# A change to a kernel

A Trainium2 kernel in raw Bass. Each change is traced through the code before it is run; then its result is given, and at the end why.

## The inputs

From the reference program:

~~~python
kernel_name = 'mk_xattn_ffn_d1_seqx_r8_4abb95'
~~~

The reference program's inputs, by name, type and shape:

~~~text
x: float32 [8, 128, 256]
ctx_2048: float32 [8, 128, 256]
L0_xattn_ssm_kernel: float32 [16, 256]
L0_xattn_D: float32 [16]
L0_ffn_router_w: float32 [16, 256]
L0_ffn_router_bias: float32 [16]
L0_ffn_expert_gate_w: float32 [16, 128, 256]
L0_ffn_expert_up_w: float32 [16, 128, 256]
L0_ffn_expert_down_w: float32 [16, 256, 128]
L0_ffn_shared_gate_w: float32 [128, 256]
L0_ffn_shared_up_w: float32 [128, 256]
L0_ffn_shared_down_w: float32 [256, 128]
~~~

## The kernel

This version passes the check below. Parts that the changes do not touch are left out, as marked.

~~~python
from contextlib import ExitStack
import concourse.bass as bass
from concourse import mybir
from concourse.alu_op_type import AluOpType as ALU
F32 = mybir.dt.float32
F32R = mybir.dt.float32r
ACT = mybir.ActivationFunctionType
AX_X = mybir.AxisListType.X
P = 128
B = 8
L = 256
CH = L // P
HEADS = 16
HD = 8
PAIRS = HD * (HD + 1) // 2
E = 16
TOPK = 4
F = 128
WE = 6 * P
GU = 4 * P
GROUPS = [4, 4]
NG = len(GROUPS)
NBM = max(GROUPS)
B0 = [sum(GROUPS[:g]) for g in range(NG)]
STEPS = E + 1
HB = 4
BLOCKS = HEADS // HB
POOL_TERMS = 3
WARM_UP = 37
KVJ = 2
KV0 = 4
BC = HB * HD
ROWS = (STEPS - 2) // 3
LOOP_E = 3
AFTER = 2 + LOOP_E * BLOCKS
RING = 3
NTM = NBM * P
TOKEN_HALVES = (slice(0, NTM // 2), slice(NTM // 2, NTM))
R_LAST = (NG * STEPS - 1) % RING
EPS = 1e-5
SENT = -3.0e38
TAKEN = -1.0e38
SCW = E + TOPK
PAIR_AT = [sum(HD - e for e in range(d)) for d in range(HD)]
def build(nc, kpad, dskip, d_rows, ctx_t, x_nat, x_t, w_all, router_t, bias_rows, out_t):
    with ExitStack() as ctx:
        def sb(name, shape, dt=F32):
            return ctx.enter_context(nc.sbuf_tensor(name, shape, dt))
        def sem(name):
            return ctx.enter_context(nc.semaphore(name))
# ... lines 51 to 57 left out
        W = NBM * CH * PAIRS
        ZW = NBM * CH * BC
        kv = sb("kv", [P, 2, HB, W])
        Y = sb("Y", [P, 2, HB, W])
        Z = sb("Z", [P, 2, HD, ZW])
# ... lines 63 to 68 left out
        hlo = sb("hlo", [P, 2, CH, NTM], F32R)
# ... lines 70 to 100 left out
        acc = [ctx.enter_context(nc.psum_tensor(f"acc{c}", [P, 512], F32)) for c in range(CH)]
        G = ctx.enter_context(nc.psum_tensor("G", [P, 512], F32))
        U = ctx.enter_context(nc.psum_tensor("U", [P, 512], F32))
        CB = ctx.enter_context(nc.psum_tensor("CB", [P, 512], F32))
        C = [ctx.enter_context(nc.psum_tensor(f"C{i}", [P, 512], F32)) for i in range(3)]
        cw_dram = nc.dram_tensor("combine_rows", (NG, E, NTM), F32, kind="Internal")
        toep_dram = nc.dram_tensor("toep_rows", (HEADS, P + L), F32, kind="Internal")
# ... lines 108 to 152 left out
        s_hh = sem("h_hi")
        s_hl = sem("h_lo")
# ... lines 155 to 184 left out
        def gsl(g):
            return slice(B0[g] * CH, (B0[g] + GROUPS[g]) * CH)
        def lncols(i):
            return (4 * i, NBM) if i < 2 else (6 + i, 1) if i < 6 else (12, NBM)
        def wcols(s, first, n):
            return wraw[:, bass.ds(s * WE + first, n)]
        def toeplitz_rows(rows, h0, h1):
            return bass.AP(rows.tensor, rows.offset + h0 * (P + L) + 1, [[1, P], [P + L, h1 - h0], [1, L]])
        toep_h = toep[:, :].rearrange("p (h l) -> p h l", h=HEADS)
        d_diag = Z[:, 1, 0:2, :].rearrange("p e (h n) -> p (e h) n", n=P)
        def conv_bank(h):
            return (C[0], C[1], C[2], CB)[h]
        def routed_bank(g):
            return G if g else C[1]
        def routed_up_bank(g):
            return U if g else C[0]
        def idle_bank(h):
            return (CB, U)[h % 2]
        def xn_bank(k):
            return (G, U, C[1], C[2])[k]
        def x1_row(b):
            return C[b // 2][:, (b % 2) * L:(b % 2 + 1) * L]
        CW0 = 2 * E
        cw_rows = xnat[CW0:CW0 + E, B - 2:B, :].rearrange("p b l -> p (b l)")
        def cw_all(r):
            return xnat[:, 2 * r:2 * r + 2, :].rearrange("p b l -> p (b l)")
        x1_first = x1T[:, gsl(0), :].rearrange("p (k c) n -> p k c n", c=CH)
        def result_part(t, g, c):
            return t[:, gsl(g), :].rearrange("p (a c) n -> p c a n", c=CH)[:, c]
        def query_half(g, a):
            return qT[:, gsl(g), :].rearrange("p (a c) n -> p a (c n)", a=2)[:, a, :]
        TERMS = [(d, d, 0, d) for d in range(HD)] + [(d, HD - d, d, 0) for d in range(1, HD)]
        def terms(tt, g, k, buf, first, last):
            y = Y[:, buf].rearrange("p h (c n) -> p h c n", n=PAIRS)
            q = qT[:, gsl(g), bass.ds(k * BC, BC)].rearrange("p c (h i) -> p h c i", i=HD)
            z = Z[:, buf].rearrange("p e (c h j) -> p e h c j", h=HB, j=HD)
            for d, e, qi, zj in TERMS[first:last]:
                ins = tt(z[:, e, :, :, zj:zj + HD - d], y[:, :, :, PAIR_AT[d]:PAIR_AT[d] + HD - d],
                         q[:, :, :, qi:qi + HD - d], ALU.mult)
            return ins
# ... lines 225 to 241 left out
            def combine_row(g, e, r):
                row = cw_dram.ap()[g, bass.ds(e, 1), :].to_broadcast([P, NTM])
                sp.dma_start(cw_all(r), row).then_inc(s_cw[r], 16)
# ... lines 245 to 269 left out
            def rsqrt(i):
                pool.wait_ge(s_var, i + 1)
                c, n = lncols(i)
                tt(rstd[:, c:c + n], veps[:, c:c + n], mhalf[:, 0:n], ALU.pow).then_inc(s_rstd, 1)
            def kv_block(g, k, buf, first=0, last=HD):
                x = ctxT[:, gsl(g), bass.ds(k * BC, BC)].rearrange("p c (h i) -> p h c i", i=HD)
                dst = kv[:, buf, :, :].rearrange("p h (c n) -> p h c n", n=PAIRS)
                for d in range(first, last):
                    ins = tt(dst[:, :, :, PAIR_AT[d]:PAIR_AT[d] + HD - d], x[:, :, :, 0:HD - d],
                             x[:, :, :, d:HD], ALU.mult)
                if last == HD:
                    ins.then_inc(s_kv, 1)
            def pool_terms(k):
                pool.wait_ge(s_y, HB * (k + 1))
                if k >= 2:
                    pool.wait_ge(s_xsum, k - 1)
                terms(tt, 0, k, k % 2, HD, HD + POOL_TERMS).then_inc(s_pterms, 1)
            def add_half(k):
                pool.wait_ge(s_terms, k + 1)
                pool.wait_ge(s_pterms, k)
                z = Z[:, k % 2]
                tt(z[:, 0:2, :], z[:, 0:2, :], z[:, 4:6, :], ALU.add).then_inc(s_zp, 1)
            def gate_up_lo(n, r, s):
                pool.wait_ge(s_wgh, n + 1)
                tt(wlo[:, r, 0:GU], wcols(s, 0, GU), whi[:, r, 0:GU].bitcast(F32), ALU.subtract).then_inc(s_wgl, 1)
            def act_lo(g, n, r):
                pool.wait_ge(s_ah, n + 1)
                nt = GROUPS[g] * P
                tt(alo[:, r, 0:nt], av[:, r, 0:nt], ahi[:, r, 0:nt].bitcast(F32), ALU.subtract).then_inc(s_al, 1)
# ... lines 299 to 342 left out
                def lo_parts(n, n_at, s):
                    gate_up_lo(n + 2, (n_at + 2) % RING, s + 2)
                    act_lo(g, n, n_at % RING)
                def turn(k, rest, first):
                    for j in range(LOOP_E):
                        n = n0 + 2 + j
                        lo_parts(k * LOOP_E + n, n, k * LOOP_E + (2 + j))
                        if rest and j == 0:
                            kv_block(g + 1, k + 1, 0, first=KVJ)
                        if first and j == 2:
                            pool.wait_ge(s_conv, k * HB + HB * (BLOCKS + 2))
                            kv_block(g + 1, k + 2, 0, last=KVJ)
# ... lines 355 to 372 left out
            def normalise(i, dst, src):
                act.wait_ge(s_nb, i + 1)
                c, n = lncols(i)
                for b in range(n):
                    ins = nc.scalar.activation(dst(b), src(b), ACT.Identity, bias=nbias[:, c + b:c + b + 1],
                                               scale=rstd[:, c + b:c + b + 1])
                ins.then_inc(s_norm, 1)
            def query_rows(g):
                act.wait_ge(s_x[g], 16)
                act.wait_ge(s_nb, g + 1)
                if g:
                    act.wait_ge(s_qtp, 2 * g)
                c, n = lncols(g)
                for b in range(n):
                    ins = nc.scalar.activation(hn[:, b, :], xnat[:, B0[g] + b, :], ACT.Identity,
                                               bias=nbias[:, c + b:c + b + 1], scale=rstd[:, c + b:c + b + 1])
                    if b % 2:
                        ins.then_inc(s_qn, 1)
            def queries(g):
                act.wait_ge(s_qtp, 2 * g + 1)
                ins = nc.scalar.copy(query_half(g, 0), acc[0][:, :])
                if g:
                    act.wait_ge(s_qtp, 2 * g + 2)
                    ins = nc.scalar.copy(query_half(g, 1), acc[1][:, :])
                ins.then_inc(s_q, 1)
            def evacuate(g, k, buf, bank, first=0, last=HB):
                for h in range(first, last):
                    act.wait_ge(s_conv, k * HB + (HB * BLOCKS * g + h + 1))
                    nc.scalar.copy(Y[:, buf, h, :], bank(h)[:, 0:W]).then_inc(s_y, 1)
            def squares(g, k, buf):
                x = ctxT[:, gsl(g), k * BC:(k + 1) * BC].rearrange("p c (h i) -> p h c i", i=HD)
                dst = kv[:, buf, :, :].rearrange("p h (c n) -> p h c n", n=PAIRS)
                nc.scalar.activation(dst[:, :, :, 0:HD], x, ACT.Square).then_inc(s_sq, 1)
            def gate_up_hi(r, s):
                nc.scalar.copy(whi[:, r, 0:GU], wcols(s, 0, GU)).then_inc(s_wgh, 1)
            def down_hi(r, s):
                nc.scalar.copy(whi[:, r, GU:WE], wcols(s, GU, WE - GU)).then_inc(s_wdh, 1)
            def silu(g, n, bank=G):
                act.wait_ge(s_g, n + 1)
                nt = GROUPS[g] * P
                nc.scalar.activation(sg[:, 0:nt], bank[:, 0:nt], ACT.Silu).then_inc(s_silu, 1)
            def act_hi(g, n, r):
                act.wait_ge(s_a, n + 1)
                nt = GROUPS[g] * P
                nc.scalar.copy(ahi[:, r, 0:nt], av[:, r, 0:nt]).then_inc(s_ah, 1)
            def x1_block(k):
                act.wait_ge(s_xsum, k + 1)
                nc.scalar.copy(x1_first[:, k], xn_bank(k)[:, L:2 * L].rearrange("p (c n) -> p c n", c=CH)).then_inc(s_x1f, 1)
            def norm_block(k):
                normalise(2 + k, lambda b: hn[:, 0, :], lambda b: xn_bank(k)[:, 0:L])
            def h_hi_block(k):
                act.wait_ge(s_htp, k + 1)
                nc.scalar.copy(hhi[:, 0, :, k * P:(k + 1) * P],
                               acc[k % 2][:, 0:L].rearrange("p (c n) -> p c n", c=CH)).then_inc(s_hh, 1)
            def scores(g):
                if g:
                    act.wait_ge(s_lsum, g)
                    src = logits[:, :, :]
                else:
                    act.wait_ge(s_lg, 1)
                    src = C[0][:, 0:NBM * E].rearrange("p (b e) -> p b e", e=E)
                nc.scalar.activation(score[:, :, :], src, ACT.Sigmoid).then_inc(s_sc, 1)
            def combine_in_place(g):
                act.wait_ge(s_ctp, g + 1)
                if g:
                    act.wait_ge(s_cst, 16 * g)
                nc.scalar.copy(cw_rows, C[2][CW0:CW0 + E, :]).then_inc(s_cwt, 1)
                nc.scalar.copy(combT[:, :], C[2][:, :]).then_inc(s_comb, 1)
            act.dma_start(dcol[:, :], d_rows).then_inc(s_dcol, 16)
            act.dma_start(krow[:, :], kpad).then_inc(s_k, 16)
            act.dma_start(drow[:, :], dskip).then_inc(s_k, 16)
            act.dma_start(rraw[:, :], router_t).then_inc(s_router, 16)
            act.dma_start(bias[:, :], bias_rows).then_inc(s_bias, 16)
            act.wait_ge(s_const, 1)
            nc.scalar.copy(act_scratch[:, :], mhalf[:, :])
            act.wait_ge(s_ctx[0], 16)
            squares(0, 0, 0)
            squares(0, 1, 1)
            query_rows(0)
            act.wait_ge(s_router, 16)
            nc.scalar.copy(router_w[:, :, 0:E], rraw[:, :].rearrange("p (c e) -> p c e", c=CH)).then_inc(s_rhi, 1)
            queries(0)
            evacuate(0, 0, 0, conv_bank)
            squares(0, 2, 0)
            query_rows(1)
            evacuate(0, 1, 1, conv_bank)
            squares(0, 3, 1)
            queries(1)
            act.wait_ge(s_terms, 1)
            evacuate(0, 2, 0, conv_bank, 0, 2)
            x1_block(0)
            evacuate(0, 2, 0, conv_bank, 2)
            act.wait_ge(s_ctx[1], 16)
            squares(1, 0, 0)
            act.wait_ge(s_terms, 2)
            act.wait_ge(s_pterms, 1)
            evacuate(0, 3, 1, conv_bank, 0, 2)
            norm_block(0)
            x1_block(1)
            evacuate(0, 3, 1, conv_bank, 2)
            h_hi_block(0)
            act.wait_ge(s_w[0], 16)
            gate_up_hi(0, 0)
            down_hi(0, 0)
            norm_block(1)
            x1_block(2)
            h_hi_block(1)
            act.wait_ge(s_terms, 3)
            act.wait_ge(s_pterms, 2)
            evacuate(1, 0, 0, idle_bank, 0, 2)
            norm_block(2)
            evacuate(1, 0, 0, idle_bank, 2)
            h_hi_block(2)
            act.wait_ge(s_w[1], 16)
            gate_up_hi(1, 1)
            norm_block(3)
            h_hi_block(3)
            scores(0)
            for g in range(NG):
                n0 = g * STEPS
                nxt = g + 1 < NG
                silu(g, n0)
                gate_up_hi((n0 + 2) % RING, 2)
                down_hi((n0 + 1) % RING, 1)
                act_hi(g, n0, n0 % RING)
                silu(g, n0 + 1, routed_bank(g))
                combine_in_place(g)
                if g == 0:
                    act.wait_ge(s_w[2], 16)
                    act.wait_ge(s_toep, 16)
                def turn(k, conv):
                    for j in range(LOOP_E):
                        n = n0 + 2 + j
                        silu(g, k * LOOP_E + n)
                        gate_up_hi((n + 2) % RING, k * LOOP_E + (4 + j))
                        down_hi((n + 1) % RING, k * LOOP_E + (3 + j))
                        if conv and j == 2:
                            act.wait_ge(s_terms, k + (BLOCKS * (g + 1) + 1))
                            evacuate(g + 1, k + 1, 0, conv_bank)
                        act_hi(g, k * LOOP_E + n, n % RING)
                        if conv and j == 0:
                            nc.scalar.copy(toep_w[:, :, :].rearrange("p h l -> p (h l)"),
                                           toep[:, bass.ds(k * HB * L + HB * L, HB * L)]).then_inc(s_tw, 1)
                gate_up_hi((n0 + 3) % RING, 3)
                down_hi((n0 + 2) % RING, 2)
                act_hi(g, n0 + 1, (n0 + 1) % RING)
                with act.Fori(0, BLOCKS - 1) as k:
                    turn(k, nxt)
                turn(BLOCKS - 1, False)
                for s in range(AFTER, STEPS):
                    n = n0 + s
                    silu(g, n)
                    if s + 2 < STEPS or nxt:
                        gate_up_hi((n + 2) % RING, (s + 2) % STEPS)
                    if s + 1 < STEPS or nxt:
                        down_hi((n + 1) % RING, (s + 1) % STEPS)
                    if s + 1 < STEPS or nxt:
                        act_hi(g, n, n % RING)
                    if nxt and s == 14:
                        normalise(6, lambda b: hn[:, b, :], x1_row)
                    if nxt and s == 15:
                        act.wait_ge(s_htp, BLOCKS + 1)
                        nc.scalar.copy(hhi[:, 1, 0, :], C[2][:, :]).then_inc(s_hh, 1)
                        nc.scalar.copy(hhi[:, 1, 1, :], C[0][:, :]).then_inc(s_hh, 1)
                if nxt:
                    scores(g + 1)
            for i, t in enumerate(TOKEN_HALVES):
                act.wait_ge(s_a_last, i + 1)
                nc.scalar.copy(ahi[:, R_LAST, t], av[:, R_LAST, t]).then_inc(s_ah_last, 1)
        @block.vector
        def _(dve):
            tt = nc.vector.tensor_tensor
            chain = [0]
            def link(ins):
                chain[0] += 1
                ins.then_inc(s_chain, 1)
                dve.wait_ge(s_chain, chain[0])
            def statistics(i, rows):
                c, n = lncols(i)
                for b in range(n):
                    ins = nc.vector.bn_stats(stats[:, b, :], rows(b))
                link(ins)
                for b in range(n):
                    ins = nc.vector.bn_aggr(mv[:, c + b, :], stats[:, b, :])
                link(ins)
                nc.vector.tensor_scalar(veps[:, c:c + n], mv[:, c:c + n, 1], EPS, None,
                                        ALU.add).then_inc(s_var, 1)
            def did(ins):
                chain[0] += 1
                ins.then_inc(s_chain, 1)
                return chain[0]
            def norm_bias(i):
                dve.wait_ge(s_rstd, i + 1)
                c, n = lncols(i)
                nc.vector.scalar_tensor_tensor(out=nbias[:, c:c + n], in0=mv[:, c:c + n, 0], scalar=-1.0,
                                               in1=rstd[:, c:c + n], op0=ALU.mult, op1=ALU.mult).then_inc(s_nb, 1)
            def add_to_x(g, k, buf):
                z = Z[:, buf, 0, :].rearrange("p (b c n) -> p b c n", c=CH, n=BC)
                if g == 0:
                    x = x1_first[:, k].rearrange("p c (b n) -> p c b n", n=BC)
                    z = z.rearrange("p b c n -> p c b n")
                else:
                    x = x1T[:, gsl(g), bass.ds(k * BC, BC)].rearrange("p (b c) n -> p b c n", c=CH)
                tt(x, x, z, ALU.add).then_inc(s_x1, 1)
            def first_terms(k):
                dve.wait_ge(s_y, HB * (k + 1))
                if k >= 2:
                    dve.wait_ge(s_xsum, k - 1)
                if k == 0:
                    ins = terms(tt, 0, k, k % 2, 0, len(TERMS))
                else:
                    terms(tt, 0, k, k % 2, 0, HD)
                    ins = terms(tt, 0, k, k % 2, HD + POOL_TERMS, len(TERMS))
                ins.then_inc(s_terms, 1)
            def first_block(k):
                z = Z[:, k % 2]
                c, _ = lncols(2 + k - 1)
                if k < BLOCKS:
                    first_terms(k)
                if k >= 1:
                    dve.wait_ge(s_xn, k)
                    seen = did(nc.vector.bn_stats(stats[:, 0, :], xn_bank(k - 1)[:, 0:L]))
                if 2 <= k < BLOCKS:
                    h_lo_block(k - 2)
                if k >= 1:
                    dve.wait_ge(s_chain, seen)
                    seen = did(nc.vector.bn_aggr(mv[:, c, :], stats[:, 0, :]))
                if k < BLOCKS:
                    dve.wait_ge(s_terms, k + 1)
                    if k == 0:
                        four = did(tt(z[:, 0:4, :], z[:, 0:4, :], z[:, 4:8, :], ALU.add))
                    else:
                        dve.wait_ge(s_pterms, k)
                        four = did(tt(z[:, 2:4, :], z[:, 2:4, :], z[:, 6:8, :], ALU.add))
                if k >= 1:
                    dve.wait_ge(s_chain, seen)
                    nc.vector.tensor_scalar(veps[:, c:c + 1], mv[:, c:c + 1, 1], EPS, None, ALU.add).then_inc(s_var, 1)
                if k < BLOCKS:
                    if k >= 1:
                        dve.wait_ge(s_zp, k)
                    dve.wait_ge(s_chain, four)
                    tt(z[:, 0:2, :], z[:, 0:2, :], z[:, 2:4, :], ALU.add).then_inc(s_two, 1)
                if k == BLOCKS:
                    h_lo_block(k - 2)
                if k >= 1:
                    norm_bias(2 + k - 1)
                if k == BLOCKS - 1:
                    dve.wait_ge(s_two, BLOCKS)
                    link(tt(z[:, 0, :], z[:, 0, :], z[:, 1, :], ALU.add))
                    add_to_x(0, k, k % 2)
            def next_terms(g, k, first, last):
                return terms(tt, g, k, 0, first, last)
            def next_sums(g, k):
                z = Z[:, 0]
                for i, half in enumerate((4, 2, 1)):
                    if i == 0:
                        dve.wait_ge(s_terms, k + (BLOCKS * g + 1))
                    else:
                        dve.wait_ge(s_sum, 3 * k + (3 * BLOCKS * (g - 1) + i))
                    tt(z[:, 0:half, :], z[:, 0:half, :], z[:, half:2 * half, :], ALU.add).then_inc(s_sum, 1)
                dve.wait_ge(s_sum, 3 * k + (3 * BLOCKS * (g - 1) + 3))
                add_to_x(g, k, 0)
            def down_lo(n, r, s):
                dve.wait_ge(s_wdh, n + 1)
                tt(wlo[:, r, GU:WE], wcols(s, GU, WE - GU), whi[:, r, GU:WE].bitcast(F32),
                   ALU.subtract).then_inc(s_wdl, 1)
            def activations(g, n, r, at, uses=None, last=False, up_bank=U):
                nt = GROUPS[g] * P
                dve.wait_ge(s_silu, n + 1)
                gate = sg
                if at is not None:
                    if uses is None:
                        dve.wait_ge(s_spr, g + 1)
                        weights = CB[:, 0:nt]
                    else:
                        dve.wait_ge(s_cw[r], uses)
                        weights = cw_all(r)[:, 0:nt]
                    tt(tw[:, 0:nt], sg[:, 0:nt], weights, ALU.mult).then_inc(s_t, 1)
                    dve.wait_ge(s_t, at + 1)
                    gate = tw
                dve.wait_ge(s_u, n + 1)
                if last:
                    for t in TOKEN_HALVES:
                        tt(av[:, r, t], gate[:, t], up_bank[:, t], ALU.mult).then_inc(s_a_last, 1)
                else:
                    tt(av[:, r, 0:nt], gate[:, 0:nt], up_bank[:, 0:nt], ALU.mult).then_inc(s_a, 1)
            def loaded(g, s):
                return 16 * (ROWS * g + (s - 2) // RING + 1)
            def h_lo_block(k):
                dve.wait_ge(s_hh, k + 1)
                tt(hlo[:, 0, :, k * P:(k + 1) * P], acc[k % 2][:, 0:L].rearrange("p (c n) -> p c n", c=CH),
                   hhi[:, 0, :, k * P:(k + 1) * P].bitcast(F32), ALU.subtract).then_inc(s_hl, 1)
            def sum_logits(g, bank):
                dve.wait_ge(s_lg, g + 1)
                parts = bank[:, 0:NBM * 2 * E].rearrange("p (b i e) -> p b i e", i=2, e=E)
                link(nc.vector.tensor_copy(logits[:, :, :], parts[:, :, 0, :]))
                tt(logits[:, :, :], logits[:, :, :], parts[:, :, 1, :], ALU.add).then_inc(s_lsum, 1)
            def combine(g):
                n = GROUPS[g]
                dve.wait_ge(s_sc, g + 1)
                dve.wait_ge(s_cinit, 2)
                link(tt(choice[:, 0:n, 0:E], score[:, 0:n, :],
                        bias[:, :].unsqueeze(1).to_broadcast([P, n, E]), ALU.add))
                for b in range(n):
                    ins = nc.vector.max(top[:, b, :], choice[:, b, 0:E])
                link(ins)
                link(nc.vector.memset(top[:, 0:n, TOPK:8], SENT))
                for b in range(n):
                    ins = nc.vector.match_replace(out=left[:, b, :], in_to_replace=top[:, b, :],
                                                  in_values=choice[:, b, :], imm_value=TAKEN)
                link(ins)
                link(tt(chosen[:, 0:n, :], choice[:, 0:n, 0:E], left[:, 0:n, 0:E], ALU.not_equal))
                link(tt(wts[:, 0:n, :], score[:, 0:n, :], chosen[:, 0:n, :], ALU.mult))
                summed = did(nc.vector.tensor_reduce(tot[:, 0:n], wts[:, 0:n, :], AX_X, ALU.add))
                activations(g, g * STEPS, g * STEPS % RING, None)
                dve.wait_ge(s_chain, summed)
                link(nc.vector.tensor_scalar(tot[:, 0:n], tot[:, 0:n], 1e-20, None, ALU.add))
                link(nc.vector.reciprocal(tinv[:, 0:n], tot[:, 0:n]))
                inverse = tinv[:, 0:n].unsqueeze(2).to_broadcast([P, n, E])
                whole = comb[:, 0:n, CW0:CW0 + E].bitcast(F32)
                tt(whole, wts[:, 0:n, :], inverse, ALU.mult)
                link(tt(comb[:, 0:n, 0:E], wts[:, 0:n, :], inverse, ALU.mult))
                tt(comb[:, 0:n, E:2 * E], whole, comb[:, 0:n, 0:E].bitcast(F32),
                   ALU.subtract).then_inc(s_cx, 1)
            def result(g):
                for c in range(CH):
                    dve.wait_ge(s_acc, CH * g + c + 1)
                    if g == 0:
                        x = x1_first[:, :, c, :]
                        y = acc[c][:, :].rearrange("p (k n) -> p k n", k=BLOCKS)
                    else:
                        x = x1T[:, gsl(g), :].rearrange("p (b c) n -> p c b n", c=CH)[:, c]
                        y = acc[c][:, :].rearrange("p (b n) -> p b n", n=P)
                    tt(x, y, x, ALU.add).then_inc(s_res, 1)
            nc.vector.memset(comb[:, :, :].bitcast(F32), 0.0).then_inc(s_cinit, 1)
            nc.vector.memset(choice[:, :, :], SENT).then_inc(s_cinit, 1)
            dve.wait_ge(s_x[0], 16)
            statistics(0, lambda b: xnat[:, b, :])
            dve.wait_ge(s_dcol, 16)
            dve.wait_ge(s_const, 1)
            tt(d_diag, flip[:, :].unsqueeze(1).to_broadcast([P, HB, P]),
               dcol[:, 0:HB].unsqueeze(2).to_broadcast([P, HB, P]), ALU.mult).then_inc(s_ddiag, 1)
            dve.wait_ge(s_ctx[0], 16)
            x = ctxT[:, gsl(0), 0:BC].rearrange("p c (h i) -> p h c i", i=HD)
            dst = kv[:, 0, :, :].rearrange("p h (c n) -> p h c n", n=PAIRS)
            for d in range(1, KV0):
                ins = tt(dst[:, :, :, PAIR_AT[d]:PAIR_AT[d] + HD - d], x[:, :, :, 0:HD - d], x[:, :, :, d:HD], ALU.mult)
                if d == 1:
                    dve.wait_ge(s_k, 32)
                    tt(krow[:, P:P + 1], krow[:, P:P + 1], drow[:, :], ALU.add).then_inc(s_kd, 1)
                    norm_bias(0)
            ins.then_inc(s_kv0, 1)
            dve.wait_ge(s_toep0, 16)
            dve.wait_ge(s_ddiag, 1)
            tt(toep_h[:, 0:HB, 0:P], toep_h[:, 0:HB, 0:P], d_diag, ALU.add).then_inc(s_tdiag, 1)
            dve.wait_ge(s_x[1], 16)
            statistics(1, lambda b: xnat[:, NBM + b, :])
            dve.wait_ge(s_rhi, 1)
            tt(router_w[:, :, E:2 * E], rraw[:, :].rearrange("p (c e) -> p c e", c=CH),
               router_w[:, :, 0:E].bitcast(F32), ALU.subtract).then_inc(s_rlo, 1)
            dve.wait_ge(s_qtp, 2)
            nc.vector.tensor_copy(query_half(0, 1), acc[1][:, :]).then_inc(s_q1, 1)
            norm_bias(1)
            dve.wait_ge(s_q1, 1)
            dve.wait_ge(s_q, 1)
            dve.wait_ge(s_xT[0], 16)
            for k in range(BLOCKS + 1):
                first_block(k)
            dve.wait_ge(s_w[0], 16)
            down_lo(0, 0, 0)
            dve.wait_ge(s_bias, 16)
            dve.wait_ge(s_const, 3)
            nc.vector.tensor_copy(sel[:, :], selcol[:, 0:1].to_broadcast([P, P])).then_inc(s_sel, 1)
            h_lo_block(BLOCKS - 1)
            combine(0)
            for g in range(NG):
                n0 = g * STEPS
                nxt = g + 1 < NG
                down_lo(n0 + 1, (n0 + 1) % RING, 1)
                if g:
                    result(g - 1)
                if nxt:
                    dve.wait_ge(s_q, g + 2)
                    dve.wait_ge(s_xT[g + 1], 16)
                activations(g, n0 + 1, (n0 + 1) % RING, g * E, up_bank=routed_up_bank(g))
                down_lo(n0 + 2, (n0 + 2) % RING, 2)
                def turn(k):
                    for j in range(LOOP_E):
                        n = n0 + 2 + j
                        activations(g, k * LOOP_E + n, n % RING, k * LOOP_E + (g * E + 1 + j), k * 16 + loaded(g, 2 + j))
                        down_lo(k * LOOP_E + (n + 1), (n + 1) % RING, k * LOOP_E + (3 + j))
                        if nxt and j == 0:
                            dve.wait_ge(s_y, k * HB + (HB * BLOCKS * (g + 1) + HB))
                            dve.wait_ge(s_x1, k + 1)
                            next_terms(g + 1, k, 0, 7)
                        if nxt and j == 1:
                            next_terms(g + 1, k, 7, len(TERMS)).then_inc(s_terms, 1)
                            next_sums(g + 1, k)
                with dve.Fori(0, BLOCKS) as k:
                    turn(k)
                for s in range(AFTER, STEPS):
                    n = n0 + s
                    if nxt and s == 14:
                        dve.wait_ge(s_xn, BLOCKS + 1)
                        statistics(6, x1_row)
                    activations(g, n, n % RING, g * E + s - 1, loaded(g, s), not nxt and s == STEPS - 1)
                    if s + 1 < STEPS or nxt:
                        down_lo(n + 1, (n + 1) % RING, (s + 1) % STEPS)
                    if nxt and s == 14:
                        norm_bias(6)
                    if nxt and s == 15:
                        for c, src in enumerate((C[2], C[0])):
                            dve.wait_ge(s_hh, BLOCKS + c + 1)
                            ins = tt(hlo[:, 1, c, :], src[:, :], hhi[:, 1, c, :].bitcast(F32), ALU.subtract)
                        ins.then_inc(s_hl, 1)
                if nxt:
                    sum_logits(g + 1, C[1])
                    combine(g + 1)
            for i, t in enumerate(TOKEN_HALVES):
                dve.wait_ge(s_ah_last, i + 1)
                tt(alo[:, R_LAST, t], av[:, R_LAST, t], ahi[:, R_LAST, t].bitcast(F32),
                   ALU.subtract).then_inc(s_al_last, 1)
            result(NG - 1)
        @block.tensor
        def _(pe):
            mm = nc.tensor.matmul
            def keep_busy(n, bank):
                for i in range(n):
                    nc.tensor.transpose(bank[:, 0:P], ident[:, :], ident[:, :])
            def queries(g, a):
                pe.wait_ge(s_qn, 2 * g + a + 1)
                if g:
                    pe.wait_ge((s_q, s_q1)[a], g)
                for b in (2 * a, 2 * a + 1):
                    for c in range(CH):
                        at = (b % 2) * L + c * P
                        ins = nc.tensor.transpose(acc[a][:, at:at + P], hn[:, b, c * P:(c + 1) * P], ident[:, :])
                ins.then_inc(s_qtp, 1)
            def convolve(g, h, buf, out, matrices):
                m = kv[:, buf, h, :].rearrange("p (b c n) -> p b c n", c=CH, n=PAIRS)
                y = out[:, 0:W].rearrange("p (b c n) -> p b c n", c=CH, n=PAIRS)
                near, far = matrices[:, 0:P], matrices[:, P:L]
                mm(y[:, :, 0, :], near, m[:, :, 0, :], start=True, stop=True)
                mm(y[:, :, 1, :], near, m[:, :, 1, :], start=True, stop=False)
                mm(y[:, :, 1, :], far, m[:, :, 0, :], start=False, stop=True).then_inc(s_conv, 1)
            def convolve_first(k, first=0, last=HB):
                pe.wait_ge(s_kv, k + 1)
                pe.wait_ge(s_sq, k + 1)
                for h in range(first, last):
                    if k:
                        pe.wait_ge(s_y, HB * (k - 1) + h + 1)
                    convolve(0, h, k % 2, conv_bank(h), toep_h[:, HB * k + h, :])
            def sum_block(k):
                pe.wait_ge(s_two, k + 1)
                if k == 0:
                    pe.wait_ge(s_xT[0], 16)
                out = xn_bank(k)[:, L:2 * L].rearrange("p (c b n) -> p c b n", c=CH, n=BC)
                z = [Z[:, k % 2, e, :].rearrange("p (b c n) -> p c b n", c=CH, n=BC) for e in range(2)]
                x = x1_first[:, k].rearrange("p c (b n) -> p c b n", n=BC)
                mm(out, ident[:, :], x, start=True, stop=False)
                mm(out, ident[:, :], z[0], start=False, stop=False)
                mm(out, ident[:, :], z[1], start=False, stop=True).then_inc(s_xsum, 1)
            def x1_rows_block(k):
                if k < BLOCKS - 1:
                    pe.wait_ge(s_x1f, k + 1)
                else:
                    pe.wait_ge(s_x1, 1)
                for c in range(CH):
                    ins = nc.tensor.transpose(xn_bank(k)[:, c * P:(c + 1) * P], x1_first[:, k, c, :], ident[:, :])
                ins.then_inc(s_xn, 1)
            def h_block(k):
                pe.wait_ge(s_norm, k + 1)
                if k == 0:
                    pe.wait_ge(s_q, NG)
                if k >= 2:
                    pe.wait_ge(s_hl, k - 1)
                for c in range(CH):
                    ins = nc.tensor.transpose(acc[k % 2][:, c * P:(c + 1) * P], hn[:, 0, c * P:(c + 1) * P],
                                              ident[:, :])
                ins.then_inc(s_htp, 1)
            def product3(out, whi_, wlo_, xhi, xlo, start, stop):
                mm(out, whi_, xhi, start=start, stop=False, skip_group_check=True)
                mm(out, whi_, xlo, start=False, stop=False, skip_group_check=True)
                return mm(out, wlo_, xhi, start=False, stop=stop, skip_group_check=True)
            def router_first(b, lo_count=None):
                out = C[0][:, b * E:(b + 1) * E]
                for c in range(CH):
                    h = hhi[:, 0, c, b * P:(b + 1) * P]
                    mm(out, h, router_w[:, c, 0:E], start=(c == 0), stop=False)
                    mm(out, h, router_w[:, c, E:2 * E], start=False, stop=False)
                if lo_count is not None:
                    pe.wait_ge(s_hl, lo_count)
                for c in range(CH):
                    ins = mm(out, hlo[:, 0, c, b * P:(b + 1) * P], router_w[:, c, 0:E], start=False,
                             stop=(c == CH - 1))
                return ins
            def router(g, b, bank):
                at = b * 2 * E
                for c in range(CH):
                    h1, h2 = (t[:, g % 2, c, b * P:(b + 1) * P] for t in (hhi, hlo))
                    mm(bank[:, at:at + 2 * E], h1, router_w[:, c, :], start=(c == 0), stop=False,
                       skip_group_check=True)
                    ins = mm(bank[:, at:at + E], h2, router_w[:, c, 0:E], start=False, stop=(c == CH - 1),
                             skip_group_check=True)
                return ins
            def combine_turned(g):
                pe.wait_ge(s_cx, g + 1)
                for b in range(GROUPS[g]):
                    ins = nc.tensor.transpose(C[2][:, b * P:(b + 1) * P], comb[:, b, :].bitcast(F32), ident[:, :])
                ins.then_inc(s_ctp, 1)
            def spread(g):
                pe.wait_ge(s_comb, g + 1)
                pe.wait_ge(s_sel, 1)
                if g:
                    pe.wait_ge(s_t, (g - 1) * E + 1)
                mm(CB[:, 0:GROUPS[g] * P], sel[:, :], combT[:, 0:GROUPS[g] * P], start=True,
                   stop=True).then_inc(s_spr, 1)
            def hidden(g, r, half, out, t=slice(0, NTM)):
                for c in range(CH):
                    at = (2 * half + c) * P
                    ins = product3(out[:, t], whi[:, r, at:at + P], wlo[:, r, at:at + P],
                                   hhi[:, g % 2, c, t], hlo[:, g % 2, c, t], c == 0, c == CH - 1)
                return ins
            def gate(g, n, r, bank=G):
                pe.wait_ge(s_wgl, n + 1)
                hidden(g, r, 0, bank).then_inc(s_g, 1)
            def up(g, r, bank=U):
                hidden(g, r, 1, bank).then_inc(s_u, 1)
            def down(g, n, r, first=False, last=False, with_spread=False):
                nt = GROUPS[g] * P
                pe.wait_ge(s_ah, n + 1)
                pe.wait_ge(s_wdl, n + 1)
                chunk = [slice(GU + c * P, GU + (c + 1) * P) for c in range(CH)]
                for c in range(CH):
                    mm(acc[c][:, 0:nt], whi[:, r, chunk[c]], ahi[:, r, 0:nt], start=first, stop=False,
                       skip_group_check=True)
                    mm(acc[c][:, 0:nt], wlo[:, r, chunk[c]], ahi[:, r, 0:nt], start=False, stop=False,
                       skip_group_check=True)
                if with_spread:
                    spread(g)
                pe.wait_ge(s_al, n + 1)
                for c in range(CH):
                    ins = mm(acc[c][:, 0:nt], whi[:, r, chunk[c]], alo[:, r, 0:nt], start=False, stop=last,
                             skip_group_check=True)
                    if last:
                        ins.then_inc(s_acc, 1)
            def down_last():
                def part(c, w, x, t, stop=False):
                    return mm(acc[c][:, t], w[:, R_LAST, GU + c * P:GU + (c + 1) * P], x[:, R_LAST, t], start=False,
                              stop=stop, skip_group_check=True)
                pe.wait_ge(s_wdl, NG * STEPS)
                for i, t in enumerate(TOKEN_HALVES):
                    pe.wait_ge(s_ah_last, i + 1)
                    part(0, whi, ahi, t)
                    part(0, wlo, ahi, t)
                    part(1, whi, ahi, t)
                pe.wait_ge(s_al_last, len(TOKEN_HALVES))
                every = slice(0, NTM)
                part(0, whi, alo, every, stop=True).then_inc(s_acc, 1)
                part(1, wlo, ahi, every)
                part(1, whi, alo, every, stop=True).then_inc(s_acc, 1)
            pe.wait_ge(s_const, 3)
            keep_busy(WARM_UP, acc[1])
            queries(0, 0)
            pe.wait_ge(s_kv0, 1)
            pe.wait_ge(s_tdiag, 1)
            convolve_first(0, 0, 2)
            queries(0, 1)
            convolve_first(0, 2)
            pe.wait_ge(s_toep1, 16)
            convolve_first(1)
            queries(1, 0)
            queries(1, 1)
            pe.wait_ge(s_toep, 16)
            convolve_first(2, 0, 2)
            sum_block(0)
            convolve_first(2, 2, 3)
            x1_rows_block(0)
            convolve_first(2, 3)
            convolve_first(3, 0, 2)
            sum_block(1)
            convolve_first(3, 2, 3)
            x1_rows_block(1)
            convolve_first(3, 3)
            h_block(0)
            pe.wait_ge(s_y, HB * BLOCKS)
            keep_busy(18, CB)
            sum_block(2)
            h_block(1)
            x1_rows_block(2)
            pe.wait_ge(s_rlo, 1)
            router_first(0)
            pe.wait_ge(s_kv, BLOCKS + 1)
            pe.wait_ge(s_sq, BLOCKS + 1)
            pe.wait_ge(s_norm, 2)
            for h in range(HB):
                if h >= 2:
                    pe.wait_ge(s_y, HB * BLOCKS + h - 1)
                convolve(1, h, 0, idle_bank(h), toep_h[:, h, :])
            x1_rows_block(3)
            h_block(2)
            pe.wait_ge(s_hl, 2)
            router_first(1)
            half_a, half_b = TOKEN_HALVES
            pe.wait_ge(s_wgl, 1)
            hidden(0, 0, 0, G, half_a)
            pe.wait_ge(s_y, HB * BLOCKS + HB)
            hidden(0, 0, 1, U, half_a)
            keep_busy(3, CB)
            h_block(3)
            pe.wait_ge(s_hl, 3)
            router_first(2)
            keep_busy(3, CB)
            pe.wait_ge(s_hh, BLOCKS)
            router_first(3, BLOCKS).then_inc(s_lg, 1)
            hidden(0, 0, 0, G, half_b).then_inc(s_g, 1)
            hidden(0, 0, 1, U, half_b).then_inc(s_u, 1)
            for g in range(NG):
                n0 = g * STEPS
                nxt = g + 1 < NG
                if g:
                    pe.wait_ge(s_silu, n0)
                    gate(g, n0, n0 % RING)
                    pe.wait_ge(s_a, n0)
                    up(g, n0 % RING)
                    down(g - 1, n0 - 1, (n0 - 1) % RING, last=True)
                if g:
                    pe.wait_ge(s_silu, n0 + 1)
                gate(g, n0 + 1, (n0 + 1) % RING, routed_bank(g))
                if g:
                    combine_turned(g)
                    pe.wait_ge(s_a, n0 + 1)
                else:
                    pe.wait_ge(s_sc, 1)
                up(g, (n0 + 1) % RING, routed_up_bank(g))
                if g == 0:
                    combine_turned(g)
                    down(g, n0, n0 % RING, first=True, with_spread=True)
                if g:
                    spread(g)
                    pe.wait_ge(s_res, CH * g)
                    down(g, n0, n0 % RING, first=True)
                def turn(k, conv):
                    for j in range(LOOP_E):
                        n = n0 + 2 + j
                        pe.wait_ge(s_silu, k * LOOP_E + n)
                        gate(g, k * LOOP_E + n, n % RING)
                        if conv and j == 2:
                            pe.wait_ge(s_kv, k + (BLOCKS * (g + 1) + 2))
                            pe.wait_ge(s_tw, k + 1)
                            for h in range(HB):
                                convolve(g + 1, h, 0, conv_bank(h), toep_w[:, h, :])
                        pe.wait_ge(s_a, k * LOOP_E + n)
                        up(g, n % RING)
                        down(g, k * LOOP_E + (n - 1), (n - 1) % RING)
                with pe.Fori(0, BLOCKS - 1) as k:
                    turn(k, nxt)
                turn(BLOCKS - 1, False)
                for s in range(AFTER, STEPS):
                    n = n0 + s
                    pe.wait_ge(s_silu, n)
                    gate(g, n, n % RING)
                    if nxt and s == 14:
                        pe.wait_ge(s_x1, 1 + BLOCKS)
                        for b in range(NBM):
                            for c in range(CH):
                                ins = nc.tensor.transpose(x1_row(b)[:, c * P:(c + 1) * P],
                                                          x1T[:, (B0[1] + b) * CH + c, :], ident[:, :])
                        ins.then_inc(s_xn, 1)
                    pe.wait_ge(s_a, n)
                    up(g, n % RING)
                    down(g, n - 1, (n - 1) % RING)
                    if nxt and s == 15:
                        pe.wait_ge(s_norm, BLOCKS + 1)
                        for c, dst in enumerate((C[2], C[0])):
                            for b in range(NBM):
                                ins = nc.tensor.transpose(dst[:, b * P:(b + 1) * P], hn[:, b, c * P:(c + 1) * P],
                                                          ident[:, :])
                        ins.then_inc(s_htp, 1)
                if nxt:
                    pe.wait_ge(s_hl, BLOCKS + 1)
                    for b in range(NBM):
                        ins = router(g + 1, b, C[1])
                    ins.then_inc(s_lg, 1)
            down_last()
def kernel(x, ctx_2048, L0_xattn_ssm_kernel, L0_xattn_D, L0_ffn_router_w, L0_ffn_router_bias,
           L0_ffn_expert_gate_w, L0_ffn_expert_up_w, L0_ffn_expert_down_w, L0_ffn_shared_gate_w,
           L0_ffn_shared_up_w, L0_ffn_shared_down_w):
    import numpy as np
    import concourse.bacc as bacc
    from concourse.bass_utils import run_bass_kernel_spmd
    def positions_first(a):
        return np.ascontiguousarray(np.asarray(a).reshape(B, P, CH, P).transpose(3, 0, 2, 1).reshape(P, B * CH, P))
    def tokens_first(a):
        a = np.asarray(a)
        first = a[:NBM].reshape(NBM, BLOCKS, BC, CH, P).transpose(4, 1, 3, 0, 2).reshape(P, NBM * CH, P)
        second = a[NBM:].reshape(NBM, P, CH, P).transpose(3, 0, 2, 1).reshape(P, NBM * CH, P)
        return np.ascontiguousarray(np.concatenate([first, second], 1))
    def with_shared(shared, experts):
        return np.concatenate([np.asarray(shared)[None], np.asarray(experts)], 0)
    def in_first(w):
        return w.reshape(STEPS, F, CH, P).transpose(3, 0, 2, 1).reshape(P, STEPS, CH * F)
    xs = np.asarray(x)
    gate = in_first(with_shared(L0_ffn_shared_gate_w, L0_ffn_expert_gate_w))
    up = in_first(with_shared(L0_ffn_shared_up_w, L0_ffn_expert_up_w))
    down = with_shared(L0_ffn_shared_down_w, L0_ffn_expert_down_w).transpose(2, 0, 1)
    ker = np.asarray(L0_xattn_ssm_kernel)
    arrays = {
        "kernel_rows": np.ascontiguousarray(np.concatenate([np.zeros((HEADS, P), ker.dtype), ker], 1)),
        "d_skip": np.ascontiguousarray(np.asarray(L0_xattn_D).reshape(HEADS, 1)),
        "d_rows": np.ascontiguousarray(np.broadcast_to(np.asarray(L0_xattn_D), (P, HEADS))),
        "ctx_t": np.ascontiguousarray(positions_first(ctx_2048)[::-1]),
        "x_nat": np.ascontiguousarray(xs),
        "x_t": tokens_first(xs),
        "w_all": np.ascontiguousarray(np.concatenate([gate, up, down], 2).reshape(P, STEPS * WE)),
        "router_t": np.ascontiguousarray(
            np.asarray(L0_ffn_router_w).reshape(E, CH, P).transpose(2, 1, 0).reshape(P, CH * E)),
        "bias_rows": np.ascontiguousarray(np.broadcast_to(np.asarray(L0_ffn_router_bias), (P, E))),
    }
    nc = bacc.Bacc("TRN2", target_bir_lowering=False, num_devices=1)
    args = [nc.dram_tensor(name, a.shape, mybir.dt.from_np(a.dtype), kind="ExternalInput").ap()
            for name, a in arrays.items()]
    out = nc.dram_tensor("out_t", (P, B * CH, P), F32, kind="ExternalOutput").ap()
    build(nc, *args, out)
    r = run_bass_kernel_spmd(nc, [arrays], core_ids=[0])
    got = r.results[0]["out_t"]
    first = got[:, :NBM * CH].reshape(P, BLOCKS, CH, NBM, BC).transpose(3, 1, 4, 2, 0).reshape(NBM, P, L)
    second = got[:, NBM * CH:].reshape(P, NBM, CH, P).transpose(1, 3, 2, 0).reshape(NBM, P, L)
    return np.ascontiguousarray(np.concatenate([first, second], 0))
~~~

## The check

Each version is built for the chip and then run in the instruction-level simulator with its race detector on. The run must end, and the outputs must be finite and agree with the reference within bounds. A version can fail by a data race, a semaphore race, a deadlock, NaN or inf, wrong values, a read of memory that it has not written, or a refusal by the build. The simulator fills memory that was never written with NaN and refuses most reads of bytes that still belong to an earlier tile. The race detector takes semaphore waits and drains, with what follows from them, as order. Queue order serves between TensorE's matmuls and transposes, except in the row-tile case below; on another engine it does not order a compute instruction's write after an earlier compute instruction's read, whatever the distance. It also counts as data races, when nothing orders them, two engines on one PSUM bank and 32-partition quadrant, reads included; two matmuls from different row tiles of one tiling mode into one bank and quadrant; and two Pool instructions in which different Q7 cores both read or both write the same 16 partitions, the cores being counted from each operand's start partition. A wait on an engine's compute instruction covers its earlier compute instructions. Most reads of SBUF or PSUM bytes last written under another tensor's name are refused, padding included.

## Change 1, to the kernel above

~~~diff
--- before.py
+++ after.py
@@ -592,8 +592,6 @@
                 if k >= 1:
                     dve.wait_ge(s_xn, k)
                     seen = did(nc.vector.bn_stats(stats[:, 0, :], xn_bank(k - 1)[:, 0:L]))
-                if 2 <= k < BLOCKS:
-                    h_lo_block(k - 2)
                 if k >= 1:
                     dve.wait_ge(s_chain, seen)
                     seen = did(nc.vector.bn_aggr(mv[:, c, :], stats[:, 0, :]))
@@ -616,10 +614,13 @@
                     h_lo_block(k - 2)
                 if k >= 1:
                     norm_bias(2 + k - 1)
+                if 2 <= k < BLOCKS - 1:
+                    h_lo_block(k - 2)
                 if k == BLOCKS - 1:
                     dve.wait_ge(s_two, BLOCKS)
                     link(tt(z[:, 0, :], z[:, 0, :], z[:, 1, :], ALU.add))
                     add_to_x(0, k, k % 2)
+                    h_lo_block(k - 2)
             def next_terms(g, k, first, last):
                 return terms(tt, g, k, 0, first, last)
             def next_sums(g, k):
~~~

### Trace

1. Hunks in order.
 - Hunk one deletes `if 2 <= k < BLOCKS: h_lo_block(k - 2)` from its place after `bn_stats` in `first_block`. It touches `hlo`, `hhi`, `acc[0]`, `acc[1]`, `s_hh`, `s_hl`.
 - Hunk two inserts `h_lo_block(k - 2)` after `norm_bias(2 + k - 1)` for `2 <= k < BLOCKS - 1`, and after `add_to_x(0, k, k % 2)` for `k == BLOCKS - 1`. It touches the same objects. No shape or bank changes.

2. Calls by hand, `BLOCKS = 4`. k=0 and k=1: none, before or after. k=2: `h_lo_block(0)`, once after `bn_stats` and now after `norm_bias(3)`. k=3: `h_lo_block(1)`, now after `add_to_x(0, 3, 1)`. k=4: `h_lo_block(2)` through the untouched `if k == BLOCKS`. Then `h_lo_block(BLOCKS - 1)` outside gives block 3. Four calls in the same order, so `s_hl` still counts 1, 2, 3, 4.

3. Can the later calls deadlock? `h_lo_block(0)` waits `s_hh >= 1`, from `h_hi_block(0)`, which needs `s_htp >= 1`, from `h_block(0)`, which needs `s_norm >= 1`, hence `s_nb >= 3`, from `norm_bias(2)` in `first_block(1)`. That is earlier. `h_lo_block(1)` needs `s_hh >= 2`, hence `norm_bias(3)` at k=2, also earlier. In the other direction, TensorE first waits on `s_hl` in `h_block(2)` (`s_hl >= 1`). That comes after `x1_rows_block(3)`, which needs `s_x1 >= 1` from `add_to_x` at k=3; block 0 was issued at k=2. The next need, `s_hl >= 2`, is met right after `add_to_x`. No cycle appears in the printed lines; the Pool calls of `rsqrt` are left out, but no printed Pool line waits on `s_hl`.

4. Are the banks `acc[0]` and `acc[1]` overwritten before the later reads? `h_block(2)` writes `acc[0]` behind `pe.wait_ge(s_hl, k - 1)`, value 1, and `h_block(3)` writes `acc[1]` behind value 2. The ScalarE read of each bank ends before `s_hh`, on which VectorE waits. Both banks stay guarded.

5. Who reads `hlo`, and behind which wait? `router_first(1)` follows `pe.wait_ge(s_hl, 2)`, `router_first(2)` follows `s_hl >= 3`, and `router_first(3, BLOCKS)` waits for 4 inside. `hidden(0, ...)` on `half_a` reads blocks 0 and 1, after the wait for 2. These hold. `router_first(0)` is called with `lo_count=None`, so its `if lo_count is not None` wait is skipped, yet it reads `hlo[:, 0, c, 0:128]`.

6. What stood for that wait before the change? TensorE runs `sum_block(2)`, `h_block(1)`, `x1_rows_block(2)`, `pe.wait_ge(s_rlo, 1)`, `router_first(0)`. `sum_block(2)` waits `s_two >= 3`, raised by the last `tt` at k=2. In the old order `h_lo_block(0)` preceded that `tt` on VectorE, and a wait on an engine's compute instruction covers its earlier compute instructions, so block 0 was covered.

7. In the new order the k=2 tail is: `tt(...)` with `s_two` to 3, then `norm_bias(3)` with `s_nb` to 4, then `h_lo_block(0)`. The `s_two` wait no longer reaches it. Does another route? `h_block(1)` waits `s_norm >= 2`; `normalise(3)` waits `s_nb >= 4`, raised just before `h_lo_block(0)`. `x1_rows_block(2)` waits `s_x1f >= 3`; `x1_block(2)` waits `s_xsum >= 3`, raised by TensorE's own `sum_block(2)`. `s_rlo` was raised before the blocks began. The earlier `s_y >= 16` comes from evacuations ahead of `norm_block(1)` on ScalarE, which need at most `s_terms` 2. None comes after the write of block 0.

8. So the VectorE write of `hlo[:, 0, :, 0:128]` and the TensorE reads in `router_first(0)` have no order. The Trainium skill's overview says the engines are independent and that unsynchronized access to one memory is a real hazard.

9. Would the read actually find unwritten bytes? After `norm_bias(3)` VectorE can start block 0 at once, since `s_hh >= 1` is raised ahead of `norm_block(1)`. TensorE still needs the ScalarE normalise, transposes, the `x1_block(2)` copy, more transposes and the `hhi` matmuls. The write most likely lands first in time, so values are probably right; NaN or a never-written read is only possible.

10. Block 1 at its new place: its readers follow `s_hl >= 2`, so that move is sound. The legal forms are unchanged, as the calls are the same.

11. Weighing: the missing order on `hlo` block 0 holds on every schedule, while stale or unwritten data depends on timing. The forecast is a data race between `h_lo_block(0)` and `router_first(0)`.

Verdict before the run: it fails with a data race (chance of passing: 4 in 100).

### Result

The version failed with a data race.

~~~text
RaceCondition: Single-core race (core 0)
READ(hlo) without proper synchronization with prior op WRITE(hlo) which is DVE instruction #84, but this READ is only synchronized with DVE instructions through #83.
Prior Instruction I-1077 : DVE TensorTensor wait:S[h_hi]>=1 out=[dt.float32r@hlo_set:[[2048, 128], [512, 2], [1, 128]]] in=[dt.float32@acc0_set:[[512, 128], [1, 256]], dt.float32@hhi_set:[[2048, 128], [512, 2], [1, 128]]] op=AluOpType.subtract  update:S[h_lo]++1
Current Instruction I-1733 :  PE Matmult out=[dt.float32@C0_set:[[512, 128], [1, 16]]] in=[dt.float32r@router_w_set:[[64, 128], [1, 16]], dt.float32r@hlo_set:[[2048, 128], [1, 128]]] start_tensor_calc=False stop_tensor_calc=False tile_size=(128, 128) tile_position=(0, 0) 
~~~

## Trying a fix

Steps 5 to 8 found this fault. DVE #84 is the `h_lo_block(0)` subtraction that updates `S[h_lo]`; the PE matmul into `C0` is `router_first(0)` reading `hlo`, ordered only through #83, likely `norm_bias(3)`. Its `lo_count` must be 1; the later readers already wait.

~~~diff
--- before.py
+++ after.py
@@ -963,5 +963,5 @@
             x1_rows_block(2)
             pe.wait_ge(s_rlo, 1)
-            router_first(0)
+            router_first(0, 1)
             pe.wait_ge(s_kv, BLOCKS + 1)
             pe.wait_ge(s_sq, BLOCKS + 1)
~~~

`lo_count=1` puts `pe.wait_ge(s_hl, 1)` before the first `hlo` read, so `h_lo_block(0)` is ordered ahead of it. That block needs `s_hh >= 1` and the k=2 steps, all fed by TensorE work issued before `router_first(0)`, so no cycle appears. No count or space changes. The bank reads stay guarded by `h_block`. The remaining risk is an order lost elsewhere by the move and hidden behind this first report. Chance of passing: 95 in 100.

The patched version passed the check.

The pass confirms that `router_first(0, 1)` supplies the missing order and that no second fault or deadlock appears; the patched version was not run on a chip. The patch cures the fault and keeps both moved calls. It holds the `hlo` matmuls of `router_first(0)`, and the TensorE instructions queued behind them, until block 0 is written. A plain `pe.wait_ge(s_hl, 1)` before that call would also serve, but holds back the `hhi` matmuls too.

## Why change 1 failed

The deciding rule is the check's: the race detector takes semaphore waits, with what follows from them, as order, and a wait on an engine's compute instruction covers its earlier compute instructions. Before the change, `sum_block(2)` waited for the `tt` that followed `h_lo_block(0)`, and so covered it. A chip is exposed too: the Trainium skill's overview calls unsynchronized access by independent engines a real hazard. Whether the read loses there was not run.

The trace in hindsight. The forecast of a data race was right. Steps 5 to 8 decided it.

Step 9 is false in "VectorE can start block 0 at once": `h_lo_block(0)` still waits for `s_hh >= 1`, and `norm_bias(3)` does not imply it, since it needs `x1_rows_block(1)` while `h_block(0)` is issued later.

The pass of the patched version settles step 3's deadlock doubt and step 10's view of block 1 for the simulator. Step 3 left Pool's `rsqrt` calls open because those call lines are left out.

To carry over. When a write moves past an instruction whose semaphore other engines wait on, list every reader of the written buffer and check that a wait, in front of the reader or through a chain of other waits, still covers the write at its new place. Look especially at calls whose optional wait argument is left at `None`.
